# A change to a kernel

A Trainium2 kernel in raw Bass. Each change is traced through the code before it is run; then its result is given, and at the end why.

## The inputs

The reference program's inputs, by name, type and shape:

~~~text
L0_attn_x: float32 [4, 1024, 256]
L0_attn_W_qkv: float32 [768, 256]
L0_attn_W_out: float32 [256, 256]
L0_ffn_shared_w1: float32 [1024, 256]
L0_ffn_shared_b1: float32 [1024]
L0_ffn_shared_w2: float32 [256, 1024]
L0_ffn_shared_b2: float32 [256]
L0_ffn_router_w: float32 [8, 256]
L0_ffn_router_b: float32 [8]
L0_ffn_spec_w1: float32 [8, 1024, 256]
L0_ffn_spec_b1: float32 [8, 1024]
L0_ffn_spec_w2: float32 [8, 256, 1024]
L0_ffn_spec_b2: float32 [8, 256]
~~~

## The kernel

This version passes the check below. Parts that the changes do not touch are left out, as marked.

~~~python
from contextlib import ExitStack, contextmanager
import concourse.bass as bass
from concourse import mybir
F32 = mybir.dt.float32
I32 = mybir.dt.int32
HALF = mybir.dt.bfloat16
ALU = mybir.AluOpType
ACT = mybir.ActivationFunctionType
X = mybir.AxisListType.X
P = 128
B, T, D = 4, 1024, 256
N_TOK = B * T
HEADS, HD = 16, 16
BUCKET = 64
FF = 1024
EXPERTS = 8
TOP = 2
KC = D // P
FC = FF // P
TILES = N_TOK // P
BT = T // P
GH = P // HD
CW = P + GH
NW = CW + GH
TILE = 2 * P
SLOT_TILES = TOP * N_TOK // TILE + EXPERTS - 1
SLOTS = SLOT_TILES * TILE
SHARED = N_TOK // TILE
HEAD = 10
TAIL = HEAD + SLOT_TILES
N_FFN = SHARED + SLOT_TILES
EW = 2 * KC * FF
ALL_W = (EXPERTS + 1) * EW
W_CHUNKS = TILES
# ... lines 35 to 43 stand in the diff
C_TRI = C_MASK + CW
C_ONE = C_TRI + P
C_REV = C_ONE + P
C_SEG = C_REV + EXPERTS
C_THR = C_SEG + EXPERTS * TILES
C_J = C_THR + TILES // 2
C_NEG = C_J + SLOT_TILES
C_RB = C_NEG + 1
C_N = C_RB + EXPERTS
def build(nc, xT_d, x_d, wqkv_d, wout_d, ffn_d, b1_d, b2_d, rw_d, const_d, out_d):
    with ExitStack() as ctx:
        def sb(name, shape, dt):
            return ctx.enter_context(nc.sbuf_tensor(name, shape, dt))
        def sem(name):
            return ctx.enter_context(nc.semaphore(name))
        def sems(name, n):
            return [sem(f"{name}{i}") for i in range(n)]
# ... lines 61 to 66 left out
        const = sb("const", [P, C_N], F32)
# ... lines 68 to 70 left out
        rw = sb("rw", [P, KC, EXPERTS], F32)
        zero = sb("zero", [P, SLOTS * 2 * D // (TILES * P)], HALF)
        logits = sb("logits", [P, TILES, EXPERTS], F32)
        gate = sb("gate", [P, TOP, TILES], F32)
# ... lines 75 to 92 left out
        wqkv = [carve("A", KC * 3 * D, HALF).rearrange("p (c n) -> p c n", c=KC) for _ in range(2)]
# ... lines 94 to 109 left out
        x2T = carve("A", D)
# ... lines 111 to 117 left out
        wqkv_f = region[:, attn_at:attn_at + KC * 3 * D].rearrange("p (c n) -> p c n", c=KC)
        n_te = TILES * EXPERTS
        r_tmp = [region[:, r_at + i * n_te:r_at + (i + 1) * n_te] for i in range(8)]
# ... lines 121 to 125 left out
        yo = [carve("B", 2 * D).rearrange("p (h n) -> p h n", h=2) for _ in range(2)]
# ... lines 127 to 129 left out
        g1 = [carve("B", D) for _ in range(4)]
        g2 = [carve("B", D) for _ in range(4)]
        acc = [carve("B", D) for _ in range(2 * GROUP)]
        cstats = carve("B", 6)
        cmv = carve("B", 2 * GROUP * 2).rearrange("p (q n) -> p q n", n=2)
        cve = carve("B", GROUP)
        crstd = [carve("B", GROUP) for _ in range(2)]
# ... lines 137 to 139 left out
        assert r_at >= sc_at + 2 * GROUP * D and at["A"] >= r_at + 8 * n_te
        bank = [ctx.enter_context(nc.psum_tensor(f"bank{i}", [P, 512], F32)) for i in range(8)]
        Q, KV, EQT, CTX, NUM, ATT, WO, X2B = bank
        ctx_ps = CTX[:, 0:KC * CW].rearrange("p (g n) -> p g n", g=KC)
        num_ps = NUM[:, 0:KC * NW].rearrange("p (g n) -> p g n", g=KC)
        H = bank[0:4]
        Y = bank[4:6]
# ... lines 147 to 153 stand in the diff
        s_num, s_attnT, s_wo = sem("s_num"), sem("s_attnT"), sem("s_wo")
        s_x2T, s_lg = sem("s_x2T"), sem("s_lg")
        s_qmax, s_qsub, s_mask, s_den, s_attn = sem("s_qmax"), sem("s_qsub"), sem("s_mask"), sem("s_den"), sem("s_attn")
        s_res, s_st, s_mv, s_x2, s_lgo = sem("s_res"), sem("s_st"), sem("s_mv"), sem("s_x2"), sem("s_lgo")
        s_expk, s_vc, s_expq, s_qTe = sem("s_expk"), sem("s_vc"), sem("s_expq"), sem("s_qTe")
        s_aTe, s_x2Te, s_xh, s_x2h, s_wh = sem("s_aTe"), sem("s_x2Te"), sem("s_xh"), sem("s_x2h"), sem("s_wh")
        s_wl, s_ve, s_rstd, s_x2l, s_xl, s_x2b = (
            sem("s_wl"), sem("s_ve"), sem("s_rstd"), sem("s_x2l"), sem("s_xl"), sem("s_x2b"))
        s_r, s_rexp, s_rsub, s_hot, s_rank, s_ranked, s_slots = (
            sem("s_r"), sem("s_rexp"), sem("s_rsub"), sem("s_hot"), sem("s_rank"), sem("s_ranked"), sem("s_slots"))
        ld_rows, ld_b2, ld_res, st_y = sems("ld_rows", 2), sems("ld_b2", 2), sems("ld_res", 2), sems("st_y", 2)
        ld_sc, st_sc = sems("ld_sc", 4), sems("st_sc", 4)
        ld_acc, ld_g, st_out = sems("ld_acc", 2 * GROUP), sems("ld_g", GROUP), sems("st_out", 2 * GROUP)
        s_T, s_h, s_y = sem("s_T"), sem("s_h"), sem("s_y")
        s_XT, s_g, s_hh = sem("s_XT"), sem("s_g"), sem("s_hh")
# ... lines 169 to 174 stand in the diff
                eng.wait_ge(semaphore, n)
            if not isinstance(n, int) and (alone or eng.engine == mybir.EngineType.Pool):
                eng.sem_inc(s_passed, 1)
        def live(t, lag, n=TILES):
            return not isinstance(t, int) or 0 <= t - lag < n
        @contextmanager
        def loop(eng, start, end, by):
            with eng.Fori(0, (end - start) // by) as n:
                yield n * by + start
        def steps_A(eng, step):
            for t in range(BT - 1):
                step(t, t)
            with loop(eng, BT - 1, TILES - 1, BT) as t0:
                for j in range(BT):
# ... lines 189 to 203 left out
        out_v = out_d.rearrange("(t p) n -> t p n", p=P)
# ... lines 205 to 221 left out
        def _(sp):
            sp.dma_start(wqkv_f, wqkv_d).then_inc(s_wq, 16)
            sp.dma_start(xT[0], xT_d[:, :, 0:TILE]).then_inc(ld_xT[0], 16)
            sp.dma_start(const[:], const_d).then_inc(s_const, 16)
            sp.dma_start(b2s[:], b2_d[EXPERTS:EXPERTS + 1, :].rearrange("a n -> (a n)").partition_broadcast(P))\
                .then_inc(ld_b2s, 16)
            sp.dma_start(wout, wout_d).then_inc(s_w0, 16)
            sp.dma_start(rw[:], rw_d).then_inc(s_w0, 16)
            sp.dma_start(b1[:], b1_d).then_inc(s_w0, 16)
            sp.dma_start(stage[0], ffn_d[0]).then_inc(ld_w[0], 16)
            zero_v = slot_d.rearrange("s n -> (s n)").rearrange("(t p m) -> t p m", t=TILES, p=P)
            def step(t, k):
                if live(t, 0):
                    wait(sp, s_res, t - 3)
                    sp.dma_start(xr[k % 4], one(x_v, t)).then_inc(ld_xr[k % 4], 16)
                if k % 2 == 0 and live(t, -2) and (isinstance(t, int) or k < BT - 2):
                    wait(sp, s_xl, t)
                    src = xT_d[:, :, (t + 2) * P:(t + 4) * P] if isinstance(t, int) else \
                        xT_d[:, :, bass.ds((t + 2) * P, TILE)]
                    sp.dma_start(xT[half_of(k + 2)], src).then_inc(ld_xT[half_of(k + 2)], 16)
                if not isinstance(t, int) and k == BT - 2:
                    wait(sp, s_xl, t, alone=True)
                    sp.dma_start(xT[0], xT_d[:, :, bass.ds((t + 2) * P, TILE)]).then_inc(ld_xT[0], 16)
                if live(t, 4):
                    wait(sp, s_x2l, t - 3)
                    sp.dma_start(one(tok_v, t - 4), x2s[k % 2]).then_inc(st_rows[k % 2], 16)
                    wait(sp, s_x2b, t - 3)
# ... lines 249 to 270 stand in the diff
            sc_v = tok_d.rearrange("(g t p) n -> g p t n", t=GROUP, p=P)
            y_tok, y_slot = tiles_of(ytok_d), tiles_of(yslot_d)
            def of(view, i):
                return view[i] if isinstance(i, int) else view[bass.ds(i, 1)].rearrange("a p h n -> p (a h) n")
# ... lines 275 to 280 stand in the diff
                        .then_inc(ld_res[j % 2 if isinstance(j, int) else p], 16)
                else:
                    e = sp.value_load(expert_i[0:1, n:n + 1] if isinstance(n, int) else expert_i[0:1, bass.ds(n, 1)],
                                      min_val=0, max_val=EXPERTS - 1)
                    sp.dma_start(b2[p], b2_d[bass.ds(e, 1), :].rearrange("a n -> (a n)").partition_broadcast(P))\
                        .then_inc(ld_b2[p], 16)
            def store_y(i, p, view, j):
# ... lines 288 to 294 stand in the diff
                sp.dma_start(sc[g % 4], sc_v[g]).then_inc(ld_sc[g % 4], 16)
            def head(i, p):
                load_rows(i + 2, p, ffn_tok, i + 2)
# ... lines 298 to 301 left out
            for i in range(HEAD - 2):
# ... lines 303 to 306 left out
                if 4 <= i < GROUPS:
                    load_sc(i)
                head(i, i % 2)
            def load_acc(c):
                i = c // 2 + (SLOT_TILES if c // 2 >= HEAD else 0)
                wait(sp, st_y[i % 2], 16 * (i // 2 + 1))
                wait(sp, st_out[c % (2 * GROUP)], 16 * (c // (2 * GROUP)))
                sp.dma_start(acc[c % (2 * GROUP)], yt_v[c]).then_inc(ld_acc[c % (2 * GROUP)], 16)
# ... lines 315 to 321 left out
            with loop(sp, HEAD, TAIL - 3, 2) as i0:
                for p in range(2):
                    i = i0 + p
                    n = i0 + (p - HEAD)
                    load_rows(i + 2, p, ffn_slot, n + 2)
                    store_y(i, p, y_slot, n)
                    load_addend(i + 2, p, n + 2, None)
            for c in range(2 * GROUP):
                load_acc(c)
            for i in range(TAIL - 3, TAIL):
                p = i % 2
                if i + 2 < TAIL:
                    load_rows(i + 2, p, ffn_slot, i + 2 - HEAD)
                else:
                    load_rows(i + 2, p, ffn_tok, i + 2 - SLOT_TILES)
                store_y(i, p, y_slot, i - HEAD)
# ... lines 338 to 365 stand in the diff
            terms = [(0, 0), (0, 1), (1, 0)]
            def context(u, k, r):
                n = 2 * u + r
                wait(pe, s_mask, n + 1)
                if r == 0:
                    wait(pe, s_expk, u + 1)
                    wait(pe, s_vc, u + 1)
                rows_ = slice(BUCKET * r, BUCKET * (r + 1))
                for g in range(KC):
                    mm = pe.matmul(ctx_ps[:, g, :], ek[k % 2][rows_, g * P:(g + 1) * P], vx[k % 2][rows_, g, :],
                                   start=(k == 0 and r == 0 and g == 0), stop=(k == BT - 1 and r == 1),
                                   skip_group_check=True)
                mm.then_inc(s_ctx, 1)
            def project(out, k, lo, hi):
                for n, (xp, wp) in enumerate(terms):
                    for c in range(KC):
                        mm = pe.matmul(out, xs[k % 2][:, xp * KC + c, :], wqkv[wp][:, c, lo:hi],
                                       start=(n == 0 and c == 0), stop=(n == len(terms) - 1 and c == KC - 1))
                return mm
            def step(t, k):
                if live(t, 1):
                    context(t - 1, (k - 1) % BT, 0)
                    wait(pe, s_expq, t)
                    wait(pe, s_qTe, t - 1)
                    for g in range(KC):
                        mm = pe.transpose(EQT[:, g * P:(g + 1) * P], eq[(k - 1) % 2][:, g * P:(g + 1) * P], ident)
                    mm.then_inc(s_eqT, 1)
                if live(t, 2):
                    wait(pe, s_attn, t - 1)
                    wait(pe, s_aTe, t - 2)
# ... lines 396 to 413 stand in the diff
                    for r in range(2):
                        wait(pe, s_mask, 2 * (t - 1) + r + 1)
                        for g in range(KC):
                            o = g * P + BUCKET * r
                            mm = pe.matmul(num_ps[BUCKET * r:BUCKET * (r + 1), g, :],
                                           qT[(k - 1) % 2][:, o:o + BUCKET], mc[r][:, g, :], start=True, stop=True)
# ... lines 420 to 439 stand in the diff
                wait(pe, s_XT, 2 * i)
                wait(pe, ld_rows[p], 8 * (i - p) + 16)
                for h in range(2):
                    for k in range(4):
                        mm = pe.transpose(TB[h][:, k * P:(k + 1) * P], rows[p][:, h, k * P:(k + 1) * P], ident_h[:])
                    mm.then_inc(s_T, 1)
            def tile(i, p, n, more=True, ranks=False):
                if n is None:
                    base = EXPERTS * EW
                else:
                    e = pe.value_load(expert_i[0:1, n:n + 1] if isinstance(n, int) else expert_i[0:1, bass.ds(n, 1)],
                                      min_val=0, max_val=EXPERTS - 1)
                    base = pe.snap(e * EW)
                def weights(o, width):
                    return W[:, base + o:base + o + width] if n is None else W[:, bass.ds(base + o, width)]
                wait(pe, s_XT, 2 * i + 2)
                for f in range(FC):
                    wait(pe, s_g, 8 * i + f - 3)
                    for m, (part, xpart) in enumerate(terms):
                        for c in range(KC):
                            mm = pe.matmul(H[f % 4][:, 0:TILE], weights(part * ALL_W + c * FF + f * P, P),
# ... lines 461 to 472 stand in the diff
                    pe.wait_ge(s_ranked, 1)
                for f in range(FC):
                    if f % 2 == 0:
                        wait(pe, s_lo, 4 * i + f // 2 + 1)
                    for part, src in ((0, hh), (1, hh), (0, hl)):
                        w2 = weights(part * ALL_W + KC * FF + f * D, D)
                        for h in range(2):
                            mm = pe.matmul(Y[h][:, 0:D], src[:, f, h * P:(h + 1) * P], w2,
                                           start=(f == 0 and part == 0 and src is hh),
# ... lines 482 to 487 stand in the diff
                tile(1, 1, None, ranks=True)
                pe.wait_ge(s_slots, 1)
            ffn_tiles(pe, tile, first)
            tail_tiles(pe, lambda i, p, n: tile(i, p, None, not isinstance(i, int) or i + 1 < N_FFN))
        @block.scalar
        def _(act):
            def split_x(t, k):
                wait(act, ld_xT[half_of(k)], loads(t, k, 4, 1))
                wait(act, s_kv, t - 1)
                act.activation(xs[k % 2][:, 0:KC, :], xT[half_of(k)][:, :, (k % 2) * P:(k % 2 + 1) * P], ACT.Copy)\
                    .then_inc(s_xh, 1)
            def step(t, k):
                if live(t, 1):
                    wait(act, s_eqT, t)
                    wait(act, s_num, t - 2)
                    act.activation(qT[(k - 1) % 2], EQT[:, 0:D], ACT.Copy).then_inc(s_qTe, 1)
                if live(t, 2):
# ... lines 505 to 514 stand in the diff
                    wait(act, s_x2, t - 2)
                    wait(act, st_rows[(k + 1) % 2], loads(t, k, 2, -2 + k % 2))
                    act.activation(x2s[(k + 1) % 2][:, 0:D], x2[(k + 1) % 2], ACT.Copy).then_inc(s_x2h, 1)
                if live(t, 0):
                    wait(act, s_qsub, t + 1)
                    wait(act, s_eqT, t - 1)
                    act.activation(eq[k % 2], qs, ACT.Exp).then_inc(s_expq, 1)
                    wait(act, s_kv, t + 1)
                    wait(act, s_ctx, 2 * (t - 1))
# ... lines 524 to 534 stand in the diff
            def evacuate(i, p):
                for h in range(2):
                    wait(act, s_T, 2 * i + h + 1)
                    act.activation(XT[p][:, :, h, :], TB[h].rearrange("p (k n) -> p k n", k=4), ACT.Copy)\
                        .then_inc(s_XT, 1)
            def high(i, g):
# ... lines 541 to 543 left out
                act.activation(hh[:, 2 * g:2 * g + 2].rearrange("p f n -> p (f n)"), hf[g % 2], ACT.Copy)\
                    .then_inc(s_hh, 1)
            def tile(i, p, n, more=True):
                if n is not None:
                    e = act.value_load(expert_i[0:1, n:n + 1] if isinstance(n, int) else expert_i[0:1, bass.ds(n, 1)],
                                       min_val=0, max_val=EXPERTS - 1)
                for f in range(FC):
                    wait(act, s_h, 8 * i + f + 1)
                    if f % 2 == 0:
                        wait(act, s_lo, 4 * i + f // 2 - 1)
                    bias = b1[:, EXPERTS * FC + f:EXPERTS * FC + f + 1] if n is None else b1[:, bass.ds(e * FC + f, 1)]
                    act.activation(hf[f // 2 % 2][:, f % 2 * TILE:(f % 2 + 1) * TILE], H[f % 4][:, 0:TILE],
                                   ACT.Gelu_apprx_tanh, bias=bias).then_inc(s_g, 1)
                    if f % 2 == 0 and f:
                        high(i, f // 2 - 1)
                high(i, FC // 2 - 1)
                if more:
                    evacuate(i + 1, 1 - p)
            def first(tile):
                act.wait_ge(s_lgo, TILES)
# ... lines 564 to 571 left out
        def _(dve):
            def context_before(k, r):
                if k == 0 and r == 0:
                    dve.memset(mc[0][:, :, 0:CW], 0.0).then_inc(s_mask, 1)
                else:
                    dve.tensor_tensor(mc[r][:, :, 0:CW], ctx_ps, mask.unsqueeze(1).to_broadcast([P, KC, CW]),
                                      ALU.mult).then_inc(s_mask, 1)
# ... lines 579 to 582 left out
            def step(t, k):
                if live(t, 1):
                    wait(dve, s_ctx, 2 * (t - 1) + 1)
                    wait(dve, s_num, t - 1)
                    context_before((k - 1) % BT, 1)
                if live(t, 3):
# ... lines 589 to 592 left out
                    wait(dve, s_x2T, t - 4)
                    dve.tensor_scalar(x2[o], s[o], mv[o][:, 0:1], rstd[o], ALU.subtract, ALU.mult).then_inc(s_x2, 1)
                if live(t, 0):
                    wait(dve, s_q, t + 1)
                    dve.tensor_reduce(qmax, heads(Q[:, 0:D]), X, ALU.max).then_inc(s_qmax, 1)
                    wait(dve, s_qmax, t + 1)
# ... lines 599 to 604 stand in the diff
                    wait(dve, s_den, 3 * (t - 1) + 1)
                    dve.tensor_tensor(by_chunk(den), num_ps[:, :, P:CW], by_chunk(rden), ALU.max).then_inc(s_den, 1)
                    wait(dve, s_den, 3 * (t - 1) + 2)
                    dve.reciprocal(rden, den).then_inc(s_den, 1)
                    wait(dve, s_den, 3 * (t - 1) + 3)
                    wait(dve, s_attnT, t - 2)
                    dve.tensor_tensor(attn[(k - 1) % 2].rearrange("p (g h d) -> p g h d", g=KC, d=HD),
                                      num_ps[:, :, 0:P].rearrange("p g (h d) -> p g h d", d=HD),
                                      by_chunk(rden).unsqueeze(3).to_broadcast([P, KC, GH, HD]), ALU.mult)\
                        .then_inc(s_attn, 1)
                if live(t, 0):
# ... lines 616 to 618 left out
                if live(t, 2):
                    wait(dve, s_wo, t - 1)
                    wait(dve, ld_xr[(k - 2) % 4], loads(t, k, 4, 1 if k % 4 >= 2 else 0))
                    dve.tensor_tensor(s[k % 2], WO[:, 0:D], xr[(k - 2) % 4], ALU.add).then_inc(s_res, 1)
                    wait(dve, s_res, t - 1)
                    dve.bn_stats(stats, s[k % 2]).then_inc(s_st, 1)
# ... lines 625 to 647 stand in the diff
            def then(ins):
                done[0] += 1
                ins.then_inc(s_r, 1)
                dve.wait_ge(s_r, done[0])
            def te(ap):
                return ap.rearrange("p (t e) -> p t e", e=EXPERTS)
            def et(ap):
                return ap.rearrange("p (e t) -> p e t", t=TILES)
            def over_e(ap):
                return ap.unsqueeze(2).to_broadcast([P, TILES, EXPERTS])
            col = [small[:, i * TILES:(i + 1) * TILES] for i in range(8)]
            top1, top2, first_, inv, summed = col[0:5]
            rev = const[:, C_REV:C_REV + EXPERTS].unsqueeze(1).to_broadcast([P, TILES, EXPERTS])
            prob, hot1, hot2, tmp = r_tmp[1], r_tmp[2], r_tmp[3], r_tmp[4]
# ... lines 662 to 666 left out
            def pick(top, hot):
                then(dve.tensor_reduce(top, te(prob), X, ALU.max))
                then(dve.tensor_tensor(te(tmp), te(prob), over_e(top), ALU.is_equal))
                then(dve.tensor_tensor(te(tmp), te(tmp), rev, ALU.mult))
                then(dve.tensor_reduce(first_, te(tmp), X, ALU.max))
                then(dve.tensor_tensor(te(hot), rev, over_e(first_), ALU.is_equal))
            def pick_first():
                pick(top1, hot1)
                then(dve.scalar_tensor_tensor(prob, hot1, -2.0, prob, ALU.mult, ALU.add))
            def pick_second():
                pick(top2, hot2)
                dve.tensor_tensor(r_tmp[0], hot1, hot2, ALU.add).then_inc(s_hot, 1)
            def gates():
                then(dve.tensor_tensor(summed, top1, top2, ALU.add))
# ... lines 681 to 692 stand in the diff
                over = tot[:, 0:EXPERTS * nthr].rearrange("p (e j) -> p e j", j=nthr)
                then(dve.tensor_tensor(over, et(upto)[:, :, TILES - 1].unsqueeze(2).to_broadcast([P, EXPERTS, nthr]),
                                       const[:, C_THR:C_THR + nthr].unsqueeze(1).to_broadcast([P, EXPERTS, nthr]),
                                       ALU.is_gt))
                then(dve.tensor_reduce(n_e, over, X, ALU.add))
                then(dve.tensor_tensor_scan(end_e, const[:, C_ONE:C_ONE + EXPERTS], n_e, 0.0, ALU.mult, ALU.add))
                then(dve.tensor_tensor(base_e, end_e, n_e, ALU.subtract))
                then(dve.tensor_scalar(base_e, base_e, float(TILE), None, ALU.mult))
                then(dve.tensor_tensor(et(excl), et(excl), base_e.unsqueeze(2).to_broadcast([P, EXPERTS, TILES]),
                                       ALU.add))
                dve.wait_ge(s_ranked, 1)
                then(dve.tensor_tensor(te(tmp), te(tmp), excl.rearrange("p (e t) -> p t e", t=TILES), ALU.add))
                for j, hot in enumerate((hot1, hot2)):
                    then(dve.tensor_tensor(hot, hot, tmp, ALU.mult))
                    then(dve.tensor_reduce(slot_f[:, :, j], te(hot), X, ALU.add))
                then(dve.tensor_copy(slot_i[:].rearrange("p t j -> p (t j)"), slot_f[:].rearrange("p t j -> p (t j)")))
                for lo in range(0, SLOT_TILES, TILES):
                    n = min(TILES, SLOT_TILES - lo)
                    a = te(r_tmp[5])[:, 0:n, :]
                    then(dve.tensor_tensor(a, end_e.unsqueeze(1).to_broadcast([P, n, EXPERTS]),
                                           const[:, C_J + lo:C_J + lo + n].unsqueeze(2)
                                           .to_broadcast([P, n, EXPERTS]), ALU.is_le))
                    then(dve.tensor_reduce(expert_f[:, lo:lo + n], a, X, ALU.add))
                then(dve.tensor_scalar(expert_f[:], expert_f[:], float(EXPERTS - 1), None, ALU.min))
                dve.tensor_copy(expert_i[:], expert_f[:]).then_inc(s_slots, 1)
            def low(i, g):
                wait(dve, s_hh, 4 * i + g + 1)
                dve.tensor_tensor(hl[:, 2 * g:2 * g + 2].rearrange("p f n -> p (f n)"), hf[g % 2],
                                  hh[:, 2 * g:2 * g + 2].rearrange("p f n -> p (f n)"), ALU.subtract)\
                    .then_inc(s_lo, 1)
            def outputs(i, p, n, a):
                wait(dve, s_y, i + 1)
                wait(dve, st_y[p], 8 * (i - p))
                if n is None:
                    wait(dve, ld_res[a[0]], a[1])
                    for h in range(2):
                        dve.tensor_tensor(yo[p][:, h, :], Y[h][:, 0:D], res[a[0]][:, h, :], ALU.add).then_inc(s_yo, 1)
                else:
                    wait(dve, ld_b2[p], 8 * (n - p) + 16)
                    for h in range(2):
                        dve.tensor_tensor(yo[p][:, h, :], Y[h][:, 0:D], b2[p], ALU.add).then_inc(s_yo, 1)
# ... lines 734 to 770 stand in the diff
                dve.wait_ge(s_lgo, TILES)
# ... lines 772 to 786 stand in the diff
            def split_x(t, k):
                wait(pool, s_xh, t + 1)
                pool.tensor_tensor(xs[k % 2][:, KC:2 * KC, :], xT[half_of(k)][:, :, (k % 2) * P:(k % 2 + 1) * P],
                                   xs[k % 2][:, 0:KC, :], ALU.subtract).then_inc(s_xl, 1)
            def low_weights(t, k):
                wait(pool, s_wh, t + 1)
                pool.tensor_tensor(w_part(t, 1), stage[k % 2], w_part(t, 0), ALU.subtract).then_inc(s_wl, 1)
            def step(t, k):
                if live(t, -1):
                    split_x(t + 1, (k + 1) % BT if isinstance(t, int) else k + 1)
                if live(t, 3):
                    o = (k + 1) % 2
                    wait(pool, s_x2h, t - 2)
                    pool.tensor_tensor(x2s[o][:, D:2 * D], x2[o], x2s[o][:, 0:D], ALU.subtract).then_inc(s_x2l, 1)
                    wait(pool, st_res[o], loads(t, k, 2, -2 + k % 2))
                    pool.tensor_tensor(x2b[o], x2[o], b2s[:], ALU.add).then_inc(s_x2b, 1)
                if live(t, 1):
                    low_weights(t - 1, k - 1)
                if live(t, 2):
                    wait(pool, s_mv, t - 1)
                    wait(pool, s_rstd, t - 2)
                    pool.tensor_scalar(ve, mv[k % 2][:, 1:2], EPS, None, ALU.add).then_inc(s_ve, 1)
                    wait(pool, s_ve, t - 1)
                    wait(pool, s_x2, t - 3)
                    pool.tensor_tensor(rstd[k % 2], ve, neg, ALU.pow).then_inc(s_rstd, 1)
# ... lines 812 to 832 left out
            for p in range(2):
                pool.wait_ge(st_y[p], 16 * ((TAIL + 1 - p) // 2))
# ... lines 835 to 845 left out
            def inverse_deviation(m, j):
                wait(pool, s_cmv, GROUP * (m + 1))
                pool.tensor_scalar(cve, cmv[:, GROUP * j:GROUP * (j + 1), 1], EPS, None, ALU.add).then_inc(s_cve, 1)
                wait(pool, s_cve, m + 1)
                pool.tensor_tensor(crstd[j], cve, neg.to_broadcast([P, GROUP]), ALU.pow).then_inc(s_crstd, 1)
# ... lines 851 to 858 left out
def kernel(**inputs):
# ... lines 860 to 873 left out
    const = np.zeros((P, C_N), np.float32)
# ... lines 875 to 897 left out
~~~

## The check

Each version is built for the chip and then run in the instruction-level simulator with its race detector on. The run must end, and the outputs must be finite and agree with the reference within bounds. A version can fail by a data race, a semaphore race, a deadlock, NaN or inf, wrong values, a read of memory that it has not written, or a refusal by the build. The simulator fills memory that was never written with NaN and refuses most reads of bytes that still belong to an earlier tile. The race detector takes semaphore waits and drains, with what follows from them, as order. Queue order serves between TensorE's matmuls and transposes, except in the row-tile case below; on another engine it does not order a compute instruction's write after an earlier compute instruction's read, whatever the distance. It also counts as data races, when nothing orders them, two engines on one PSUM bank and 32-partition quadrant, reads included; two matmuls from different row tiles of one tiling mode into one bank and quadrant; and two Pool instructions in which different Q7 cores both read or both write the same 16 partitions, the cores being counted from each operand's start partition. A wait on an engine's compute instruction covers its earlier compute instructions. Most reads of SBUF or PSUM bytes last written under another tensor's name are refused, padding included.

## Change 1, to the kernel above

~~~diff
--- before.py
+++ after.py
@@ -35,9 +35,11 @@
 CHUNK = ALL_W // W_CHUNKS
 NEG = -0.5
 EPS = 1e-5
-A_LAG = 4
+A_LAG = 5
 GROUP = 4
 GROUPS = TILES // GROUP
+IN_YO = TILES - GROUP
+OFFSET = 2
 GUARD = 1e-6 * HD ** 0.5
 C_ID = 0
 C_MASK = C_ID + P
@@ -147,7 +149,7 @@
         TB = [b[:, :].bitcast(HALF)[:, 0:4 * P] for b in bank[6:8]]
         PRE, TOT = bank[4], bank[5]
         s_const, s_wq, s_w0, ld_b2s = sem("s_const"), sem("s_wq"), sem("s_w0"), sem("ld_b2s")
-        s_init, s_passed = sem("s_init"), sem("s_passed")
+        s_init, s_wqh, s_passed = sem("s_init"), sem("s_wqh"), sem("s_passed")
         ld_xT, ld_xr, ld_w = sems("ld_xT", 2), sems("ld_xr", 4), sems("ld_w", 2)
         st_res, st_rows, st_zero = sems("st_res", 2), sems("st_rows", 2), sem("st_zero")
         s_q, s_kv, s_eqT, s_ctx = sem("s_q"), sem("s_kv"), sem("s_eqT"), sem("s_ctx")
@@ -169,6 +171,8 @@
         s_lo, s_yo = sem("s_lo"), sem("s_yo")
         s_idx, s_cadd, s_cst, s_cmv = sem("s_idx"), sem("s_cadd"), sem("s_cst"), sem("s_cmv")
         s_cfin, s_cve, s_crstd = sem("s_cfin"), sem("s_cve"), sem("s_crstd")
+        def sums(c):
+            return acc[c % (2 * GROUP)] if c < IN_YO else yo[(SLOT_TILES + c // 2) % 2][:, c % 2, :]
         block = ctx.enter_context(nc.Block())
         def wait(eng, semaphore, n, alone=False):
             if not isinstance(n, int) or n > 0:
@@ -249,22 +253,11 @@
                     sp.dma_start(one(res_v, t - 4), x2b[k % 2]).then_inc(st_res[k % 2], 16)
                 if live(t, 0):
                     if k == 0 and isinstance(t, int):
-                        sp.wait_ge(s_init, 2)
+                        sp.wait_ge(s_init, 3)
                     sp.dma_start(one(zero_v, t), zero[:]).then_inc(st_zero, 16)
                 if live(t, -1):
                     wait(sp, s_wl, t)
                     sp.dma_start(stage[(k + 1) % 2], one(ffn_d, t + 1)).then_inc(ld_w[(k + 1) % 2], 16)
-            for t in range(BT):
-                step(t, t)
-            with loop(sp, BT, TILES - BT, BT) as t0:
-                for k in range(BT):
-                    step(t0 + k, k)
-            for t in range(TILES - BT, TILES + A_LAG):
-                step(t, t % BT)
-            sp.wait_ge(s_lgo, TILES)
-            for i in range(2):
-                sp.wait_ge(st_res[i], 16 * TILES // 2)
-                sp.wait_ge(st_rows[i], 16 * TILES // 2)
             def tiles_of(view):
                 return view.rearrange("(t h p) n -> t p h n", h=2, p=P)
             ffn_tok, ffn_slot, res_t = tiles_of(tok_d), tiles_of(slot_d), tiles_of(res_d)
@@ -275,6 +268,23 @@
             def load_rows(i, p, view, j):
                 wait(sp, s_T, 2 * (i - 1))
                 sp.dma_start(rows[p], of(view, j)).then_inc(ld_rows[p], 16)
+            for t in range(BT):
+                step(t, t)
+            with loop(sp, BT, TILES - BT, BT) as t0:
+                for k in range(BT):
+                    step(t0 + k, k)
+            for t in range(TILES - BT, TILES + A_LAG):
+                if t == TILES + 1:
+                    sp.wait_ge(s_xl, TILES)
+                    for i in range(2):
+                        sp.wait_ge(st_rows[i], 16 * 2)
+                    for i in range(2):
+                        load_rows(i, i, ffn_tok, i)
+                step(t, t % BT)
+            sp.wait_ge(s_lgo, TILES)
+            for i in range(2):
+                sp.wait_ge(st_res[i], 16 * TILES // 2)
+                sp.wait_ge(st_rows[i], 16 * TILES // 2)
             def load_addend(i, p, n, j):
                 if n is None:
                     sp.dma_start(res[j % 2 if isinstance(j, int) else p], of(res_t, j))\
@@ -288,7 +298,6 @@
                 wait(sp, s_yo, 2 * (i + 1))
                 sp.dma_start(of(view, j), yo[p]).then_inc(st_y[p], 16)
             for i in range(2):
-                load_rows(i, i, ffn_tok, i)
                 load_addend(i, i, None, i)
             def load_sc(g):
                 wait(sp, st_sc[g % 4], 16 * TOP * GROUP * (g // 4))
@@ -338,28 +347,26 @@
                 load_addend(i + 2, p, i + 2 - HEAD if i + 2 < TAIL else None, i + 2 - SLOT_TILES)
             def store_out(c):
                 wait(sp, s_cfin, c + 1)
-                sp.dma_start(out_v[c], acc[c % (2 * GROUP)]).then_inc(st_out[c % (2 * GROUP)], 16)
+                sp.dma_start(out_v[c], sums(c)).then_inc(st_out[c % (2 * GROUP)], 16)
             def tail(n):
                 i = TAIL + n
                 if i + 2 < N_FFN:
                     load_rows(i + 2, i % 2, ffn_tok, i + 2 - SLOT_TILES)
-                for q in range(GROUP):
-                    if 0 < n <= GROUPS:
-                        store_out(GROUP * (n - 1) + q)
-                    if 0 < n < GROUPS - 1 and q:
-                        load_acc(GROUP * (n + 1) + q - 1)
-                if i < N_FFN:
+                for c in range(GROUP * n - OFFSET, GROUP * (n + 1) - OFFSET):
+                    if live(c, GROUP):
+                        store_out(c - GROUP)
+                    if live(c, GROUP + 1, IN_YO - 2 * GROUP):
+                        load_acc(c + GROUP - 1)
+                if i < N_FFN - 2:
                     store_y(i, i % 2, y_tok, i - SLOT_TILES)
                 if i + 2 < N_FFN:
                     sp.dma_start(res[n % 2], res_t[i + 2 - SLOT_TILES]).then_inc(ld_res[n % 2], 16)
-                if 0 < n < GROUPS - 1:
-                    load_acc(GROUP * (n + 1) + GROUP - 1)
-            for n in range(GROUPS + 1):
+            for n in range(GROUPS + 2):
                 tail(n)
             for q in range(2 * GROUP):
                 sp.wait_ge(st_out[q], 16 * TILES // (2 * GROUP))
-            sp.wait_ge(st_y[0], 16 * ((N_FFN + 1) // 2))
-            sp.wait_ge(st_y[1], 16 * (N_FFN // 2))
+            sp.wait_ge(st_y[0], 16 * ((N_FFN - 1) // 2))
+            sp.wait_ge(st_y[1], 16 * ((N_FFN - 2) // 2))
             sp.wait_ge(st_zero, 16 * TILES)
         @block.tensor
         def _(pe):
@@ -396,18 +403,26 @@
                     for g in range(KC):
                         mm = pe.transpose(ATT[:, g * P:(g + 1) * P], attn[k % 2][:, g * P:(g + 1) * P], ident)
                     mm.then_inc(s_attnT, 1)
+                if live(t, 5):
+                    wait(pe, s_x2Te, t - 4)
+                    for g in range(KC):
+                        mm = pe.matmul(X2B[:, D:D + EXPERTS], x2T[:, g * P:(g + 1) * P], rw[:, g, :],
+                                       start=(g == 0), stop=(g == KC - 1))
+                    mm.then_inc(s_lg, 1)
+                if live(t, 0):
+                    wait(pe, s_xl, t + 1)
+                    wait(pe, s_qsub, t)
+                    project(Q[:, 0:D], k, 0, D).then_inc(s_q, 1)
+                    wait(pe, s_vc, t)
+                    if k == 0 and isinstance(t, int):
+                        pe.wait_ge(s_init, 2)
+                    project(KV[:, :], k, D, 3 * D).then_inc(s_kv, 1)
                 if live(t, 4):
                     wait(pe, s_x2, t - 3)
                     wait(pe, s_lgo, t - 4)
                     for g in range(KC):
                         mm = pe.transpose(X2B[:, g * P:(g + 1) * P], x2[k % 2][:, g * P:(g + 1) * P], ident)
                     mm.then_inc(s_x2T, 1)
-                if live(t, 0):
-                    wait(pe, s_xl, t + 1)
-                    wait(pe, s_qsub, t)
-                    project(Q[:, 0:D], k, 0, D).then_inc(s_q, 1)
-                    wait(pe, s_vc, t)
-                    project(KV[:, :], k, D, 3 * D).then_inc(s_kv, 1)
                 if live(t, 1):
                     wait(pe, s_qTe, t)
                     wait(pe, s_attn, t - 1)
@@ -420,20 +435,15 @@
                     mm.then_inc(s_num, 1)
                     context(t - 1, (k - 1) % BT, 1)
                 if live(t, 2):
+                    if k == 2 and isinstance(t, int):
+                        pe.wait_ge(s_w0, 48)
                     wait(pe, s_aTe, t - 1)
                     wait(pe, s_res, t - 2)
                     for g in range(KC):
                         mm = pe.matmul(WO[:, 0:D], attnT[k % 2][:, g * P:(g + 1) * P], wout[:, g, :],
                                        start=(g == 0), stop=(g == KC - 1))
                     mm.then_inc(s_wo, 1)
-                if live(t, 4):
-                    wait(pe, s_x2Te, t - 3)
-                    for g in range(KC):
-                        mm = pe.matmul(X2B[:, D:D + EXPERTS], x2T[:, g * P:(g + 1) * P], rw[:, g, :],
-                                       start=(g == 0), stop=(g == KC - 1))
-                    mm.then_inc(s_lg, 1)
             pe.wait_ge(s_const, 16)
-            pe.wait_ge(s_w0, 48)
             pe.wait_ge(s_init, 1)
             steps_A(pe, step)
             def turn(i, p):
@@ -461,12 +471,13 @@
                                            XT[p][:, xpart * KC + c].rearrange("p h n -> p (h n)"),
                                            start=(m == 0 and c == 0), stop=(m == len(terms) - 1 and c == KC - 1))
                     mm.then_inc(s_h, 1)
+                    if ranks and f == FC // 2:
+                        pe.wait_ge(s_yo, 2 * i)
+                        pe.wait_ge(s_hot, 1)
+                        pe.matmul(PRE[:, 0:n_te], const[:, C_TRI:C_TRI + P], r_tmp[0], start=True, stop=True)
+                        pe.matmul(TOT[:, 0:n_te], const[:, C_ONE:C_ONE + P], r_tmp[0], start=True, stop=True)\
+                            .then_inc(s_rank, 1)
                 wait(pe, s_yo, 2 * i)
-                if ranks:
-                    pe.wait_ge(s_hot, 1)
-                    pe.matmul(PRE[:, 0:n_te], const[:, C_TRI:C_TRI + P], r_tmp[0], start=True, stop=True)
-                    pe.matmul(TOT[:, 0:n_te], const[:, C_ONE:C_ONE + P], r_tmp[0], start=True, stop=True)\
-                        .then_inc(s_rank, 1)
                 if more:
                     turn(i + 1, 1 - p)
                 if ranks:
@@ -482,6 +493,7 @@
                                            stop=(f == FC - 1 and src is hl))
                 mm.then_inc(s_y, 1)
             def first(tile):
+                pe.wait_ge(s_lgo, TILES)
                 turn(0, 0)
                 pe.wait_ge(s_wl, W_CHUNKS)
                 tile(0, 0, None)
@@ -505,10 +517,6 @@
                     wait(act, s_attnT, t - 1)
                     wait(act, s_wo, t - 3)
                     act.activation(attnT[k % 2], ATT[:, 0:D], ACT.Copy).then_inc(s_aTe, 1)
-                if live(t, 4):
-                    wait(act, s_x2T, t - 3)
-                    wait(act, s_lg, t - 4)
-                    act.activation(x2T, X2B[:, 0:D], ACT.Copy).then_inc(s_x2Te, 1)
                 if live(t, -1):
                     split_x(t + 1, (k + 1) % BT if isinstance(t, int) else k + 1)
                 if live(t, 3):
@@ -524,11 +532,16 @@
                     act.activation(ek[k % 2], KV[:, 0:D], ACT.Exp).then_inc(s_expk, 1)
                     act.activation(vx[k % 2][:, :, 0:P], KV[:, D:2 * D].rearrange("p (g n) -> p g n", g=KC),
                                    ACT.Copy).then_inc(s_vc, 1)
+                if live(t, 4):
+                    wait(act, s_x2T, t - 3)
+                    wait(act, s_lg, t - 4)
+                    act.activation(x2T, X2B[:, 0:D], ACT.Copy).then_inc(s_x2Te, 1)
                 if live(t, 0):
                     wait(act, ld_w[k % 2], loads(t, k, 2, 1))
                     act.activation(w_part(t, 0), stage[k % 2], ACT.Copy).then_inc(s_wh, 1)
-            act.wait_ge(s_init, 1)
             split_x(0, 0)
+            act.wait_ge(s_wq, 16)
+            act.activation(wqkv[0][:, :, D:3 * D], wqkv_f[:, :, D:3 * D], ACT.Copy).then_inc(s_wqh, 1)
             steps_A(act, step)
             act.wait_ge(s_rsub, 1)
             act.activation(r_tmp[1], r_tmp[0], ACT.Exp).then_inc(s_rexp, 1)
@@ -599,6 +612,12 @@
                     wait(dve, s_expq, t)
                     dve.tensor_tensor(heads(qs), heads(Q[:, 0:D]), qmax.unsqueeze(2).to_broadcast([P, HEADS, HD]),
                                       ALU.subtract).then_inc(s_qsub, 1)
+                if live(t, 5):
+                    wait(dve, s_lg, t - 4)
+                    row = logits[:, t - 5, :] if isinstance(t, int) else \
+                        logits[:, bass.ds(t - 5, 1), :].rearrange("p a e -> p (a e)")
+                    dve.tensor_tensor(row, X2B[:, D:D + EXPERTS], const[:, C_RB:C_RB + EXPERTS], ALU.add)\
+                        .then_inc(s_lgo, 1)
                 if live(t, 1):
                     wait(dve, s_num, t)
                     dve.tensor_copy(by_chunk(rden), num_ps[:, :, CW:NW]).then_inc(s_den, 1)
@@ -625,23 +644,20 @@
                     wait(dve, s_rstd, t - 3)
                     wait(dve, s_st, t - 1, alone=True)
                     dve.bn_aggr(mv[k % 2], stats).then_inc(s_mv, 1)
-                if live(t, 4):
-                    wait(dve, s_lg, t - 3)
-                    row = logits[:, t - 4, :] if isinstance(t, int) else \
-                        logits[:, bass.ds(t - 4, 1), :].rearrange("p a e -> p (a e)")
-                    dve.tensor_tensor(row, X2B[:, D:D + EXPERTS], const[:, C_RB:C_RB + EXPERTS], ALU.add)\
-                        .then_inc(s_lgo, 1)
             for j in range(2):
                 dve.memset(vx[j][:, :, P:CW], 1.0)
             dve.wait_ge(s_wq, 16)
-            dve.tensor_copy(wqkv[0], wqkv_f).then_inc(s_r, 1)
+            dve.tensor_copy(wqkv[0][:, :, 0:D], wqkv_f[:, :, 0:D]).then_inc(s_r, 1)
+            dve.wait_ge(s_r, 1)
+            dve.tensor_tensor(wqkv[1][:, :, 0:D], wqkv_f[:, :, 0:D], wqkv[0][:, :, 0:D], ALU.subtract).then_inc(s_init, 1)
+            dve.wait_ge(s_wqh, 1)
+            dve.tensor_tensor(wqkv[1][:, :, D:3 * D], wqkv_f[:, :, D:3 * D], wqkv[0][:, :, D:3 * D], ALU.subtract)\
+                .then_inc(s_init, 1)
             dve.wait_ge(s_const, 16)
             for j in range(2):
                 for g in range(KC):
                     dve.tensor_scalar(mc[j][:, g, CW:NW], mask[:, P:CW], GUARD, None, ALU.mult)
             dve.tensor_copy(ident_h[:], ident)
-            dve.wait_ge(s_r, 1)
-            dve.tensor_tensor(wqkv[1], wqkv_f, wqkv[0], ALU.subtract).then_inc(s_init, 1)
             dve.memset(zero[:], 0.0).then_inc(s_init, 1)
             steps_A(dve, step)
             done = [1]
@@ -681,12 +697,13 @@
                 then(dve.reciprocal(inv, summed))
                 then(dve.tensor_tensor(gate[:, 0, :], top1, inv, ALU.mult))
                 then(dve.tensor_tensor(gate[:, 1, :], top2, inv, ALU.mult))
-            def place():
-                tot, upto, excl = r_tmp[5], r_tmp[6], r_tmp[7]
-                n_e, end_e, base_e = col[5][:, 0:EXPERTS], col[6][:, 0:EXPERTS], col[7][:, 0:EXPERTS]
+            tot, upto, excl = r_tmp[5], r_tmp[6], r_tmp[7]
+            def ranks():
                 dve.wait_ge(s_rank, 1)
                 then(dve.tensor_copy(et(tot), TOT[:, 0:n_te].rearrange("p (t e) -> p e t", e=EXPERTS)))
                 dve.tensor_copy(tmp, PRE[:, 0:n_te]).then_inc(s_ranked, 1)
+            def place():
+                n_e, end_e, base_e = col[5][:, 0:EXPERTS], col[6][:, 0:EXPERTS], col[7][:, 0:EXPERTS]
                 then(dve.tensor_tensor_scan(upto, const[:, C_SEG:C_SEG + n_te], tot, 0.0, ALU.mult, ALU.add))
                 then(dve.tensor_tensor(excl, upto, tot, ALU.subtract))
                 nthr = TILES // 2
@@ -734,37 +751,41 @@
             def combine(c):
                 b, q = c % (2 * GROUP), c % GROUP
                 if live(c, 0):
-                    wait(dve, ld_acc[b], 16 * (c // (2 * GROUP) + 1))
+                    if c < IN_YO:
+                        wait(dve, ld_acc[b], 16 * (c // (2 * GROUP) + 1))
+                    else:
+                        wait(dve, s_yo, 2 * (c // 2 + SLOT_TILES + 1))
                     wait(dve, ld_g[q], 32 * (c // GROUP + 1))
-                    dve.scalar_tensor_tensor(acc[b], g1[q], gate[:, 0, c:c + 1], acc[b], ALU.mult, ALU.add)\
+                    dve.scalar_tensor_tensor(sums(c), g1[q], gate[:, 0, c:c + 1], sums(c), ALU.mult, ALU.add)\
                         .then_inc(s_cadd, 1)
                 if live(c, GROUP):
                     o = (c - GROUP) % (2 * GROUP)
                     wait(dve, s_crstd, c // GROUP)
-                    dve.tensor_scalar(acc[o], acc[o], cmv[:, o, 0:1], crstd[o // GROUP][:, q:q + 1],
+                    dve.tensor_scalar(sums(c - GROUP), sums(c - GROUP), cmv[:, o, 0:1], crstd[o // GROUP][:, q:q + 1],
                                       ALU.subtract, ALU.mult).then_inc(s_cfin, 1)
                 if live(c, 0):
                     if q:
                         mean_variance(c - 1)
                     wait(dve, s_cadd, 2 * c + 1)
-                    dve.scalar_tensor_tensor(acc[b], g2[q], gate[:, 1, c:c + 1], acc[b], ALU.mult, ALU.add)\
+                    dve.scalar_tensor_tensor(sums(c), g2[q], gate[:, 1, c:c + 1], sums(c), ALU.mult, ALU.add)\
                         .then_inc(s_cadd, 1)
                     wait(dve, s_cadd, 2 * c + 2)
-                    dve.bn_stats(cstats, acc[b]).then_inc(s_cst, 1)
+                    dve.bn_stats(cstats, sums(c)).then_inc(s_cst, 1)
+                    if q == GROUP - 1:
+                        mean_variance(c)
             def mean_variance(c):
                 wait(dve, s_cst, c + 1)
                 dve.bn_aggr(cmv[:, c % (2 * GROUP), :], cstats).then_inc(s_cmv, 1)
-            def tile(i, p, n, c0=None, between=()):
+            def tile(i, p, n, c0=None, between={}):
                 for g in range(4):
                     low(i, g)
                     if c0 is not None:
                         combine(c0 + g)
-                    if g < len(between):
-                        between[g]()
+                    for part in between.get(g, ()):
+                        part()
                 if c0 is None:
                     outputs(i, p, n, (p, 8 * (i - p) + 16))
                 else:
-                    mean_variance(c0 + GROUP - 1)
                     m = i - TAIL
                     outputs(i, p, None, (m % 2, 16 * (HEAD // 2 + m // 2 + 1)))
             def first(tile):
@@ -772,15 +793,13 @@
                 then(dve.tensor_reduce(top1, logits[:], X, ALU.max))
                 dve.tensor_tensor(te(r_tmp[0]), logits[:], over_e(top1), ALU.subtract).then_inc(s_rsub, 1)
                 router_softmax()
-                tile(0, 0, None, between=(pick_first, pick_second))
-                tile(1, 1, None, between=(gates, lambda: None, lambda: None, place))
+                tile(0, 0, None, between={3: (pick_first, pick_second)})
+                tile(1, 1, None, between={0: (gates,), 2: (ranks,), 3: (place,)})
             ffn_tiles(dve, tile, first)
             for i in range(TAIL, N_FFN):
-                tile(i, i % 2, None, GROUP * (i - TAIL))
-            for c in range(GROUP * (N_FFN - TAIL), TILES + GROUP):
+                tile(i, i % 2, None, GROUP * (i - TAIL) - OFFSET)
+            for c in range(GROUP * (N_FFN - TAIL) - OFFSET, TILES + GROUP):
                 combine(c)
-                if c % GROUP == GROUP - 1 and live(c, 0):
-                    mean_variance(c)
         @block.gpsimd
         def _(pool):
             neg = const[:, C_NEG:C_NEG + 1]
~~~

### Trace

Constants: TILES 32, SLOT_TILES 39, HEAD 10, TAIL 49, N_FFN 55, IN_YO 28.

1. Hunks in order.
- `A_LAG` 5; new `IN_YO`, `OFFSET`.
- New semaphore `s_wqh`.
- `sums(c)`: `acc` slot, or half of `yo` for c ≥ 28.
- SP: `zero` store waits `s_init` 3; first two `load_rows` move to t = 33.
- SP tail: shifted stores and loads, `store_y` dropped for i = 53, 54, new final `st_y` counts.
- PE: logits matmul at lag 5, X2B transposes after KV, `s_init` 2 wait added, `s_w0` wait moved.
- PE: PRE/TOT matmuls move to f = 4; `s_lgo` wait before `turn(0, 0)`.
- ACT: `x2T` copy later; `s_init` wait removed; new copy into `wqkv[0][:, :, D:3 * D]`.
- DVE: logits add at lag 5; weight split by columns; three `s_init` increments.
- DVE: `ranks` split from `place`; `combine` on `sums`, shifted by 2.

2. Start-up. `s_init` is raised only by DVE: 1 after the Q-column subtract, 2 after the KV-column subtract, 3 after `memset(zero)`. The Q projection follows `pe.wait_ge(s_init, 1)`. The KV projection at t = 0 follows `s_init` 2, whose instruction follows `dve.wait_ge(s_wqh, 1)`, so ACT's columns are covered. ACT reads `wqkv_f` after `s_wq` 16. `s_r` still gets one early increment, matching `done = [1]`.

3. Does anything lose cover because `mc[..., CW:NW]` and `ident_h` now come after `s_init` 1? PE reads `mc` after `s_mask` and `ident_h` after `s_lgo` 32, both later DVE instructions, which cover earlier ones. `wout` is first read at t = 2 behind `s_w0` 48, `rw` at t = 5, and `b1` behind `s_h`. All are ordered.

4. The removed ACT wait lets `xs[0]` and `xs[1]` be written while `wqkv_f` is still loaded or read. `eq` waits `s_qsub` and `ek` waits `s_kv`, both after `s_init` 2. Whether `xs` lies under `attn_at` is decided in lines that are left out.

5. Bank X2B, tile u. The transposes (step u+4) wait `s_lgo` u, the add of tile u−1. ACT's copy waits `s_x2T` u+1 and `s_lg` u, so `x2T` is free. The logits matmul (step u+5) waits `s_x2Te` u+1. DVE's add waits `s_lg` u+1. For u = 0 these are 0 (skipped), 1, 0, 1, 1; for u = 31 they are 31, 32, 31, 32, 32, the last at t = 36, which `A_LAG` 5 reaches. The three engines form a chain, so no two share the bank.

6. A cycle in phase A? At step 10 PE waits `s_x2Te` 6, given in ACT step 9, which needs `s_kv` 10 and `s_x2T` 6 from PE step 9. PE then waits `s_lgo` 6 after its projections. DVE gives it in step 10 after `s_q` 11 and `s_lg` 6, both already issued by PE, and after `s_expq` 10 from ACT step 9. Every wait points backwards.

7. Early `load_rows(0)`, `(1)`. They read token tiles 0 to 3, two stores on each `st_rows`, hence 32 each. Stores on one semaphore are serialised by ACT's `st_rows` wait before it rewrites `x2s`, so 32 has one meaning. The `s_T` waits are −2 and 0, skipped. `s_xl` 32 covers Pool's and, through `s_xh`, ACT's last read of `xT`. What `rows` overlays is in left-out lines.

8. SP's waits on `s_lgo`, `st_res` and `st_rows` no longer precede `turn(0, 0)`. TB is banks 6 and 7, WO and X2B. `pe.wait_ge(s_lgo, TILES)` covers DVE's last X2B read, its last WO read at step 33, and ACT's copy through step 5's chain. `res` and `yo` stay behind SP's full waits via `ld_res`. The offsets of `XT`, `hf`, `hh`, `hl` against `x2s` and `x2b` are not printed.

9. Ranks. In tile 1 at f = 4, PE waits `s_yo` 2 and `s_hot` 1. DVE gives `s_hot` after `low(0, 3)` and `s_yo` 2 in `outputs(0)`, which needs `s_y` 1 from PE's tile 0. Banks 4 and 5 are then free of DVE reads. `ranks` follows `low(1, 2)`, needing `s_hh` 7, thus `s_h` 15, which PE issues before `wait_ge(s_ranked, 1)`. That wait covers both copies before Y is rewritten. `place` reads `tot` behind `then` and `tmp` behind `s_ranked`.

10. `combine`. Tiles 49 to 54 run c = −2 to 21; −2 and −1 emit nothing; the last loop runs 22 to 35. `mean_variance` runs for c−1 when q > 0 and for c when q = 3, four per group, so `s_cmv` 4 exists before `combine(4)` waits `s_crstd` 1. `bn_stats` rewrites `cstats` after `wait(dve, s_cadd, 2 * c + 2)`, on an instruction later than the `bn_aggr`. The order of combines that Pool's unprinted gathers depend on is kept.

11. `sums`. c = 28, 29 give `yo[1]`, FFN tile 53, shared tile 14, token tiles 28 and 29, wait `s_yo` 108. c = 30, 31 give `yo[0]`, tile 54, wait 110. These are the values the dropped round trip carried, and nothing writes `yo` afterwards except the combine.

12. SP tail, n = 0 to 9, c = −2 to 37. Stores cover 0 to 31 (c = 4 to 35); loads cover 8 to 27 (c = 5 to 24). `load_acc(8)` at c = 5 waits `st_out[0]` 16, stored at c = 4. `load_acc(27)` waits `st_out[3]` 48 (store 19, c = 23) and `st_y[0]` 432 (tile 52, n = 3). `combine(c)` needs the load issued at c−3. `load_rows(i + 2)` needs only `outputs(i − 1)`. The `res` reload (i ≤ 52) still follows the `s_yo` wait of `store_y`.

13. Counts. `st_y[0]` gets i = 0 to 52 even, 27 = 54 // 2; `st_y[1]` gets 26 = 53 // 2. `outputs(53)` waits 416 and `outputs(54)` 432, both reached. Each `st_out` gets four stores, 64. Stores 20 and 28 share `st_out[4]` unordered, but the only wait after them is the full 64.

14. Forecast. No printed line gives a race, a cycle or a wrong index. The riskiest new access is the early load into `rows`, closed for `xT` by `sp.wait_ge(s_xl, TILES)`; next is `turn(0, 0)`, closed by `pe.wait_ge(s_lgo, TILES)`. The remaining risk is an overlay race in the unprinted layout (steps 4, 7, 8). The version should pass.

Verdict before the run: it passes the check (chance of passing: 74 in 100).

### Result

The version passed the check.

## Why change 1 passed

A near version failed with a data race:

~~~text
PsumBankConflict: PSUM bank conflict (core 0): DVE READ(bank7) and the earlier PE WRITE(bank7) both use PSUM bank 7, partitions 0-31, and nothing orders them: the earlier instruction is PE instruction #968 and engine DVE is only synchronized with PE instructions through #960.
Prior Instruction I-1765 :  PE Matmult out=[dt.bfloat16@bank7_set+384:[[1024, 128], [1, 128]]] in=[dt.bfloat16@ident_h_set:[[128, 128], [1, 128]], dt.bfloat16@region_set+896:[[26432, 128], [1, 128]]] start_tensor_calc=True stop_tensor_calc=True is_transpose=True tile_size=(128, 128) tile_position=(0, 0)  update:S[s_T]++1
[cut]
~~~

From that version to this one:

~~~diff
--- before.py
+++ after.py
@@ -494,4 +494,5 @@
                 mm.then_inc(s_y, 1)
             def first(tile):
+                pe.wait_ge(s_lgo, TILES)
                 turn(0, 0)
                 pe.wait_ge(s_wl, W_CHUNKS)
~~~

The most exposed place is the start of the FFN phase on PE. `TB` is `bank[6:8]`, the banks that phase A calls WO and X2B. The change moves the first two `load_rows` ahead of SP's `sp.wait_ge(s_lgo, TILES)`, so the `ld_rows` wait in `turn(0, 0)` no longer implies that phase A's readers are done. In the earlier kernel that SP wait protected the same transposes. The added `pe.wait_ge(s_lgo, TILES)` restores the order: increment 32 comes from DVE's last logits add out of `X2B[:, D:D + EXPERTS]`, and it covers DVE's earlier reads of WO.

The near version lacks that line. Its message names a PE transpose into bank 7 with `ident_h` that raises `s_T`, which is `turn` writing `TB[1]`; offset 384 fits k = 3. The DVE read of bank 7 is cut from the message, but its numbers identify it. Phase A issues 30 PE instructions per tile, 960 in all, so #960 is the last logits matmul and #968 is the eighth transpose of `turn(0, 0)`. The read is the last logits add, which waits only for `s_lg` 32, raised before the transposes.

The rule comes from the message and from the Trainium skill, "PSUM — Partial Sum Buffer": two engines on one bank and quadrant need a semaphore between them, whatever the columns. That page reports a collision error and wrong reads on trn2; neither version was run on a chip.

The trace in hindsight. The forecast was right. Step 8 decided it: it saw that SP's waits no longer precede `turn(0, 0)`, mapped `TB` to WO and X2B, and closed the conflict with `pe.wait_ge(s_lgo, TILES)`. Step 14 ranked this place second, behind the early load into `rows`; the near run shows that it is a real one. Step 12 is off by one: `load_rows(i + 2)` waits for `s_T` 2(i + 1), raised by `turn(i)` inside PE's tile i − 1 behind `s_yo` 2(i − 1), so it needs `outputs(i − 2)`, not `outputs(i − 1)`. The true dependence is earlier, so the step's conclusion stands. Steps 4, 7 and 8 left overlays of `xs`, `rows`, `XT`, `hf`, `hh` and `hl` to left-out lines, and step 10 rested on Pool's unprinted gathers. The pass settles these for the simulator's race detector only.

To carry over. When a load is moved ahead of a phase-end wait on the DMA queue, list what the consumer of that load inherited from the wait. Check each PSUM bank that the next phase reuses under another name for a wait that covers its last reader.
